# A change to a kernel

A Trainium2 kernel in raw Bass. Each change is traced through the code before it is run; then its result is given, and at the end why.

## The inputs

From the reference program:

~~~python
kernel_name = 'mk_conv_attn_hybrid_d2_conv_nhwc256_r4_9e0107'
~~~

The reference program's inputs, by name, type and shape:

~~~text
x: float32 [8, 56, 56, 64]
L0_conv_W1: float32 [32, 64, 4]
L0_conv_B1: float32 [32, 4]
L0_conv_G1: float32 [32, 4]
L0_conv_Be1: float32 [32, 4]
L0_conv_M1: float32 [32, 4]
L0_conv_V1: float32 [32, 4]
L0_conv_W2: float32 [32, 3, 3, 4, 4]
L0_conv_B2: float32 [32, 4]
L0_conv_G2: float32 [32, 4]
L0_conv_Be2: float32 [32, 4]
L0_conv_M2: float32 [32, 4]
L0_conv_V2: float32 [32, 4]
L0_conv_W3: float32 [32, 4, 64]
L0_conv_B3: float32 [32, 64]
L0_conv_G3: float32 [32, 64]
L0_conv_Be3: float32 [32, 64]
L0_conv_M3: float32 [32, 64]
L0_conv_V3: float32 [32, 64]
L1_attn_ln_gamma: float32 [64]
L1_attn_ln_beta: float32 [64]
L1_attn_f_in_proj_w: float32 [256, 64]
L1_attn_f_conv_w: float32 [128, 1, 4]
L1_attn_f_conv_b: float32 [128]
L1_attn_f_x_proj_w: float32 [48, 128]
L1_attn_f_dt_proj_w: float32 [128, 16]
L1_attn_f_dt_proj_b: float32 [128]
L1_attn_f_A_log: float32 [128, 16]
L1_attn_f_D: float32 [128]
L1_attn_f_out_proj_w: float32 [64, 128]
L1_attn_b_in_proj_w: float32 [256, 64]
L1_attn_b_conv_w: float32 [128, 1, 4]
L1_attn_b_conv_b: float32 [128]
L1_attn_b_x_proj_w: float32 [48, 128]
L1_attn_b_dt_proj_w: float32 [128, 16]
L1_attn_b_dt_proj_b: float32 [128]
L1_attn_b_A_log: float32 [128, 16]
L1_attn_b_D: float32 [128]
L1_attn_b_out_proj_w: float32 [64, 128]
L1_ffn_Wr: float32 [64, 8]
L1_ffn_br: float32 [8]
L1_ffn_ln_g: float32 [8, 64]
L1_ffn_ln_b: float32 [8, 64]
L1_ffn_W1: float32 [8, 64, 256]
L1_ffn_b1: float32 [8, 256]
L1_ffn_W2: float32 [8, 256, 64]
L1_ffn_b2: float32 [8, 64]
~~~

## The kernel

This version passes the check below. Parts that the changes do not touch are left out, as marked.

~~~python
import concourse.bass as bass
from concourse import mybir
from contextlib import ExitStack
F32 = mybir.dt.float32
BF16 = mybir.dt.bfloat16
ALU = mybir.AluOpType
ACT = mybir.ActivationFunctionType
AX = mybir.AxisListType
NB, HH, WW, C = 8, 56, 56, 64
TOK = HH * WW
ROWS = 8
CH = ROWS * WW
NCH = TOK // CH
# ... lines 14 to 19 left out
DI, DS, DR, TAPS = 128, 16, 16, 4
EX, HID = 8, 256
MT = EX * HID // 128
# ... lines 23 to 35 left out
STEPS = 2 * NCH
def build(nc, T):
    ctx = ExitStack()
    with ctx:
# ... lines 40 to 111 left out
        hs = sb("hs", [DI, 3, CH])
        cb = sb("cb", [DI, 3, CH])
        hc = sb("hc", [DI, 3, CH])
# ... lines 115 to 126 left out
        wb = hs
        xn32 = cb[0:C, :, :]
# ... lines 129 to 132 left out
        ps = [ctx.enter_context(nc.psum_tensor(f"ps{i}", [128, 512], F32)) for i in range(8)]
# ... lines 134 to 149 left out
        with nc.Block() as block:
# ... lines 151 to 178 left out
            def _(dve):
# ... lines 180 to 190 left out
                then(V.tensor_tensor(w2[:, :, :].rearrange("p t (a b) -> p t a b", b=PD),
                                     w2c[:, :, :].unsqueeze(2).to_broadcast(wide),
                                     quad_mask[:, :].unsqueeze(1).unsqueeze(3).to_broadcast(wide), ALU.mult))
                dve.wait_ge(s_pool, 5)
                then(V.tensor_tensor(bng[:, :], bng[:, :], bnv[:, :], ALU.mult))
                then(V.tensor_tensor(w3c[:, :], w3c[:, :], bng[:, 18:82], ALU.mult))
# ... lines 197 to 202 left out
                then(V.tensor_tensor(bnb[:, :], bnb[:, :], bng[:, 0:18], ALU.mult))
                then(V.tensor_tensor(bnb[:, :], bnb[:, :], bnbe[:, :], ALU.add))
                then(V.tensor_scalar(nb3[:, :], bnb[:, 2:18], -1.0, None, ALU.mult))
# ... lines 206 to 208 left out
                for d in range(2):
                    then(V.tensor_tensor(wx[d][:, :, :], wx[d][:, :, :], tapw[d][:, :, :], ALU.mult))
                dve.wait_ge(s_w3x, 16 * 6)
                wide = [96, ZT, 4, C]
                then(V.tensor_tensor(w3[:, :, :, :], w3x[:, :, :].unsqueeze(2).to_broadcast(wide),
                                     four_mask[:, :].unsqueeze(1).unsqueeze(3).to_broadcast(wide), ALU.mult))
                dve.wait_ge(s_act, 2)
                for d in range(2):
                    then(V.tensor_scalar(dvec[d][:, 3:3 + DS], dvec[d][:, 3:3 + DS], -1.0, None, ALU.mult))
# ... lines 218 to 221 left out
                for e in range(EX):
                    then(V.tensor_scalar(we1[:, 2 * e:2 * e + 2, :], we1[:, 2 * e:2 * e + 2, :],
                                         lng[:, e:e + 1], None, ALU.mult))
# ... lines 225 to 261 left out
        bb_ps, cb_ps, a_ok, cb_ok = sem("bb_ps"), sem("cb_ps"), sem("a_ok"), sem("cb_ok")
        bu_ok, h_ok, hc_ok, st_ok, y_acc = (sem(n) for n in ("bu_ok", "h_ok", "hc_ok", "st_ok", "y_acc"))
# ... lines 264 to 281 left out
        def norm_mean(link, src, i):
            V, st = nc.vector, stat[:, i]
            link(V.reduce_sum(st[:, 0, :], src, axis=AX.X))
            link(V.tensor_scalar(st[:, 0, :], st[:, 0, :], 1.0 / C, None, ALU.mult))
        def norm_var(link, src, xc, i):
            V, st = nc.vector, stat[:, i]
            link(V.tensor_tensor(xc, src, bc_last(st[:, 0, :], C), ALU.subtract))
            link(V.tensor_tensor(tmp[:, 2], xc, xc, ALU.mult))
            link(V.reduce_sum(st[:, 5, :], tmp[:, 2], axis=AX.X))
            link(V.tensor_scalar(st[:, 5, :], st[:, 5, :], 1.0 / C, None, ALU.mult))
            V.tensor_scalar(st[:, 1, :], st[:, 5, :], LN_EPS, None, ALU.add).then_inc(pw_req, 1)
        def norm_again(dve, link, i, pw_n):
            V, st = nc.vector, stat[:, i]
            dve.wait_ge(pw_done, pw_n + 1)
            link(V.tensor_tensor(st[:, 3, :], st[:, 5, :], st[:, 2, :], ALU.mult))
            link(V.tensor_tensor(st[:, 3, :], st[:, 3, :], st[:, 2, :], ALU.mult))
# ... lines 298 to 316 left out
        def keep_xT(c, bank):
            return nc.scalar.activation(xT[:, c % 2, :], bank[0:C, 0:CH], ACT.Copy)
# ... lines 319 to 365 left out
        with nc.Fori(0, NB) as img:
            with nc.Block() as block:
# ... lines 368 to 511 left out
                def _(act):
                    A = nc.scalar
# ... lines 514 to 521 left out
                    def evac_h2(c):
# ... lines 523 to 525 left out
                        A.activation(h2[:, c % 2, :], ps[2][:, 0:CH], ACT.Relu,
                                     bias=bnb[:, 1:2], scale=bng[:, 1:2])
                        A.activation(h2p[:, c % 2, 0, :], ps[2][:, 0:CH], ACT.Relu,
                                     bias=bnb[:, 1:2], scale=bng[:, 1:2]).then_inc(h2_p, 1)
                    def part(c, i):
                        act.wait_ge(h2_r, 2 * c + i)
                        A.activation(h2p[:, c % 2, i, :], sp[:, i, :], ACT.Copy).then_inc(h2_p, 1)
                    def evac_xn(c):
                        act.wait_ge(xn_ps, c + 1)
                        t0 = c * CH
                        A.activation(xn[0:C, 3 + t0:3 + t0 + CH], ps[0][0:C, 0:CH], ACT.Identity,
                                     bias=gb[:, 1:2], scale=gb[:, 0:1])
                        A.activation(xn[C:128, 2 + t0:2 + t0 + CH], ps[0][0:C, 0:CH], ACT.Identity,
                                     bias=gb[:, 1:2], scale=gb[:, 0:1]).then_inc(xn_sb, 1)
                    def rectify(c, m):
# ... lines 541 to 545 left out
                        A.activation(rz[:, (c * n + m) % 4, :], ps[4 + j % 4][:, 0:CH], ACT.Relu,
# ... lines 547 to 576 left out
                def _(dve):
# ... lines 578 to 599 left out
                    def tokens_out(c):
                        r, st = res[:, c * KT:(c + 1) * KT, :], stat[:, c % 2]
                        link(V.tensor_tensor(tmp[:, 1], tmp[:, 0], bc_last(st[:, 2, :], C), ALU.mult))
# ... lines 603 to 606 left out
                        V.tensor_tensor(xnt[:, c % 2, :, 0, :], tmp[:, 1], bc_last(st[:, 4, :], C), ALU.mult)\
# ... lines 608 to 635 left out
                        c, d, z = i // 4, (i // 2) % 2, i % 2
                        t0 = c * CH
                        if i >= 8:
                            pe.wait_ge(b_sb, i - 7)
                        bank = ps[i % 8][:, 0:CH]
                        if z:
                            nc.tensor.matmul(bank, wz[d][:, :], xn[0:C, t0 + 3:t0 + 3 + CH], start=True, stop=True)\
                                .then_inc(b_ps, 1)
                        else:
                            at = t0 + 3 * d
                            nc.tensor.matmul(bank, wx[d][:, 0, :], xn[:, at:at + CH], start=True, stop=False)
                            nc.tensor.matmul(bank, wx[d][:, 1, :], xn[:, at + 2:at + 2 + CH], start=False, stop=True)\
                                .then_inc(b_ps, 1)
                @block.scalar
                def _(act):
                    for i in range(2 * STEPS):
                        c, d, z = i // 4, (i // 2) % 2, i % 2
                        act.wait_ge(b_ps, i + 1)
                        if z:
                            nc.scalar.activation(zs[d][:, c * CH:(c + 1) * CH], ps[i % 8][:, 0:CH], ACT.Silu)\
                                .then_inc(b_sb, 1)
                        else:
                            nc.scalar.activation(u[d][:, c * CH:(c + 1) * CH], ps[i % 8][:, 0:CH], ACT.Silu,
                                                 bias=dvec[d][:, 0:1]).then_inc(b_sb, 1)
            def ucols(k):
                c = chunk_of(k)
                return u[k % 2][:, c * CH:(c + 1) * CH]
            POST_AT = 3
            with nc.Block() as block:
                @block.tensor
                def _(pe):
                    def prep_dt(k):
                        d = k % 2
                        if k >= 2:
                            pe.wait_ge(yz_ok, k - 1)
                        nc.tensor.matmul(ps[0][:, 0:CH], wdt[d][:, :], ucols(k), start=True, stop=True)\
                            .then_inc(dt_ps, 1)
                    def prep_bc(k):
                        d, c = k % 2, chunk_of(k)
                        if k:
                            pe.wait_ge(bcT_sb, k)
                        for j in range(KT):
                            last = nc.tensor.matmul(ps[1][0:TT, 32 * j:32 * j + 32],
                                                    u[d][:, c * CH + j * TT:c * CH + (j + 1) * TT], wbc[d][:, :],
                                                    start=True, stop=True)
                        last.then_inc(bc_ps, 1)
                    def prep_T(k):
                        pe.wait_ge(bc_tok, k + 1)
                        out = ps[1][0:96, 0:CH // 2].bitcast(BF16)
                        for j in range(KT):
                            last = nc.tensor.transpose(out[:, j * TT:(j + 1) * TT],
                                                       bct[:, j].rearrange("p a b -> p (a b)"), identb[0:TT, 0:TT])
                        last.then_inc(bcT_ps, 1)
                    def fold(g):
                        k, s = g // DS, g % DS
                        pe.wait_ge(hc_ok, g + 1)
                        if s == 0 and k >= 2:
                            pe.wait_ge(y_tok, k - 1)
                        bank = ps[2 if k % 2 == 0 else 7]
                        for j in range(KT):
                            last = nc.tensor.matmul(bank[0:TT, j * 128:(j + 1) * 128],
                                                    hc[:, g % 3, j * TT:(j + 1) * TT], ident[:, :], is_transpose=True,
                                                    start=(s == 0 and j == 0), stop=(s == DS - 1 and j == KT - 1),
                                                    skip_group_check=True)
                        last.then_inc(y_acc, 1)
                    def post(k):
                        pe.wait_ge(y_tok, k + 1)
                        if k + 1 < STEPS:
                            pe.wait_ge(dt_ok, k + 2)
                        for j in range(KT):
                            last = nc.tensor.transpose(ps[0][:, j * TT:(j + 1) * TT], ytok[:, j * 128:(j + 1) * 128],
                                                       ident[0:TT, 0:TT])
                        last.then_inc(yT_ps, 1)
                    prep_dt(0)
                    prep_bc(0)
                    prep_T(0)
                    G = STEPS * DS
                    for g in range(G):
                        k, s = g // DS, g % DS
                        if s == 0:
# ... lines 716 to 722 stand in the diff
                                         start=True, stop=True).then_inc(cb_ps, 1)
                        if g >= 3:
                            fold(g - 3)
                        if s == POST_AT + 1 and k:
                            post(k - 1)
                        if s == 7 and k + 1 < STEPS:
                            prep_bc(k + 1)
                        if s == 8 and k + 1 < STEPS:
                            prep_dt(k + 1)
                        if s == 12 and k + 1 < STEPS:
                            prep_T(k + 1)
                    for g in range(G - 3, G):
                        fold(g)
                    post(STEPS - 1)
                @block.scalar
                def _(act):
                    A = nc.scalar
                    A.preload_act_table_set("natural_log_exp_and_others")
                    def soft_exp(k):
                        act.wait_ge(dt_x, k + 1)
                        A.activation(sp[:, 1, :], sp[:, 0, :], ACT.Exp).then_inc(dt_e, 1)
                    def soft_y(k):
                        act.wait_ge(dt_e, k + 1)
                        A.activation(sp[:, 2, :], sp[:, 1, :], ACT.Copy, bias=1.0).then_inc(dt_y, 1)
                    def soft_ln(k):
                        act.wait_ge(dt_y, k + 1)
                        A.activation(sp[:, 3, :], sp[:, 2, :], ACT.Ln).then_inc(dt_l, 1)
                    def copy_bc(k):
                        act.wait_ge(bcT_ps, k + 1)
                        A.activation(bc3[0:96, k % 2, :], ps[1][0:96, 0:CH // 2].bitcast(BF16), ACT.Copy)\
                            .then_inc(bcT_sb, 1)
                    soft_exp(0)
                    soft_y(0)
                    soft_ln(0)
                    copy_bc(0)
                    G = STEPS * DS
                    for g in range(G):
                        k, s = g // DS, g % DS
                        if s == 0:
                            act.wait_ge(dt_ok, k + 1)
                        if g >= 3:
# ... lines 764 to 773 stand in the diff
                                .then_inc(y_tok, 1)
                        if k + 1 < STEPS:
                            if s == 10:
                                soft_exp(k + 1)
                            if s == 11:
                                soft_y(k + 1)
                            if s == 12:
                                soft_ln(k + 1)
                            if s == 13:
                                copy_bc(k + 1)
                    act.wait_ge(y_acc, G)
                    A.activation(ytok[:, :], ps[2 if (STEPS - 1) % 2 == 0 else 7][0:TT, :], ACT.Copy)\
                        .then_inc(y_tok, 1)
                @block.vector
                def _(dve):
                    V = nc.vector
                    def soft_x(k):
                        dve.wait_ge(dt_ps, k + 1)
                        if k >= 2:
                            dve.wait_ge(gated, k - 1)
                        V.tensor_scalar(sp[:, 0, :], ps[0][:, 0:CH], dvec[k % 2][:, 1:2], DT_CLAMP, ALU.add, ALU.min)\
                            .then_inc(dt_x, 1)
                    def soft_rest(k):
                        dve.wait_ge(dt_y, k + 1)
                        V.scalar_tensor_tensor(sp[:, 1, :], sp[:, 2, :], -1.0, sp[:, 1, :], ALU.add, ALU.subtract)\
                            .then_inc(dt_r, 1)
                    def soft_max(k):
                        dve.wait_ge(dt_s, k + 1)
                        V.scalar_tensor_tensor(dtv[:, k % 2, :], ps[0][:, 0:CH], dvec[k % 2][:, 1:2], sp[:, 3, :],
                                               ALU.add, ALU.max).then_inc(dt_ok, 1)
                    def soft_sub(k):
                        dve.wait_ge(dt_l, k + 1)
                        dve.wait_ge(dt_r, k + 1)
                        V.tensor_tensor(sp[:, 3, :], sp[:, 3, :], sp[:, 1, :], ALU.subtract).then_inc(dt_s, 1)
                    def soft_u(k):
                        dve.wait_ge(dt_ok, k + 1)
                        V.tensor_tensor(dtu[:, k % 2, :], dtv[:, k % 2, :], ucols(k), ALU.mult).then_inc(dtu_ok, 1)
                    def split_bc(k, i):
                        if i == 0:
                            dve.wait_ge(bc_ps, k + 1)
                            if k:
                                dve.wait_ge(bcT_ps, k)
                        else:
                            dve.wait_ge(bc_part, 4 * k + i)
                        src = tile4(ps[1], 2 * DS)
                        if i == 0:
                            V.tensor_copy(bct[:, :, 0, :], src).then_inc(bc_part, 1)
                        elif i == 1:
                            V.tensor_tensor(bcr[:, :, :], src, bct[:, :, 0, :], ALU.subtract).then_inc(bc_part, 1)
                        elif i == 2:
                            V.tensor_copy(bct[:, :, 1, :], bcr[:, :, :]).then_inc(bc_part, 1)
                        elif i == 3:
                            V.tensor_tensor(bcr[:, :, :], bcr[:, :, :], bct[:, :, 1, :], ALU.subtract)\
                                .then_inc(bc_part, 1)
                        else:
                            V.tensor_copy(bct[:, :, 2, :], bcr[:, :, :]).then_inc(bc_tok, 1)
                    def y_plus_ud(k):
                        dve.wait_ge(yT_ps, k + 1)
                        V.scalar_tensor_tensor(sp[:, 0, :], ucols(k), dvec[k % 2][:, 2:3], ps[0][:, 0:CH],
                                               ALU.mult, ALU.add).then_inc(yz_ok, 1)
                    def bu(g):
                        k = g // DS
                        dve.wait_ge(bb_ps, g + 1)
                        if g % DS == 0:
                            dve.wait_ge(dtu_ok, k + 1)
                        if g >= 3:
                            dve.wait_ge(h_ok, g - 2)
                        V.tensor_tensor(dBu[:, g % 3, :], ps[3 + g % 2][:, 0:CH], dtu[:, k % 2, :], ALU.mult)\
                            .then_inc(bu_ok, 1)
                    def scan(g):
                        s, d = g % DS, (g // DS) % 2
# ... lines 845 to 855 stand in the diff
                        if s == 8:
                            soft_x(k)
                        if s == 9:
                            split_bc(k, 3)
                        if s == 11:
                            soft_rest(k)
                        if s == 12:
                            soft_sub(k)
                        if s == 13:
                            soft_max(k)
                        if s == 14:
                            soft_u(k)
                    def prepare_after(k, s):
                        if s == 7:
                            split_bc(k, 1)
                        if s == 8:
                            split_bc(k, 2)
                        if s == 9:
                            split_bc(k, 4)
                    V.memset(state[:, :, :], 0.0).then_inc(st0, 1)
                    dve.wait_ge(st0, 1)
                    soft_x(0)
                    for i in range(5):
                        split_bc(0, i)
                    soft_rest(0)
                    soft_sub(0)
                    soft_max(0)
                    soft_u(0)
                    G = STEPS * DS
                    bu(0)
                    for g in range(G):
# ... lines 887 to 892 stand in the diff
                            prepare_before(k + 1, s)
# ... lines 894 to 899 stand in the diff
                    P = nc.gpsimd
                    G = STEPS * DS
                    def gate(k):
                        c = chunk_of(k)
                        z = zs[k % 2][:, c * CH:(c + 1) * CH]
                        pool.wait_ge(yz_ok, k + 1)
                        P.tensor_tensor(z, z, sp[:, 0, :], ALU.mult).then_inc(gated, 1)
                    for g in range(G):
                        k, s, d = g // DS, g % DS, (g // DS) % 2
# ... lines 909 to 918 stand in the diff
            with nc.Block() as block:
                @block.tensor
                def _(pe):
                    def outp(c):
                        if c >= 4:
                            pe.wait_ge(o_rd, c - 3)
                        for j in range(KT):
                            t0 = c * CH + j * TT
                            for d in range(2):
                                last = nc.tensor.matmul(ps[3 + c % 4][0:TT, j * C:(j + 1) * C], zs[d][:, t0:t0 + TT],
                                                        wo[d][:, :], start=(d == 0), stop=(d == 1))
                        last.then_inc(o_ps, 1)
                    def tokens_T(c):
                        pe.wait_ge(d_tok, c + 1)
                        if c:
                            pe.wait_ge(dT_sb, c)
                            pe.wait_ge(dp_r, 2 * c - 1)
                        for j in range(KT):
                            last = nc.tensor.transpose(ps[2][:, j * TT:(j + 1) * TT],
                                                       xnt[:, c % 2, j].rearrange("p a b -> p (a b)"),
                                                       ident[0:TT, 0:TT])
                        last.then_inc(dT_ps, 1)
                    def logits(c):
                        pe.wait_ge(dT_sb, c + 1)
                        for j in range(KT):
                            last = nc.tensor.matmul(ps[7][0:TT, (c * KT + j) * EX:(c * KT + j + 1) * EX],
                                                    xn32[:, c % 2, j * TT:(j + 1) * TT], wr[:, :],
                                                    start=True, stop=True)
                        last.then_inc(lg_ps, 1)
                    for c in range(3):
                        outp(c)
                    for c in range(NCH):
                        tokens_T(c)
                        if c + 3 < NCH:
                            outp(c + 3)
                        logits(c)
                @block.scalar
                def _(act):
                    for c in range(NCH):
                        act.wait_ge(dT_ps, c + 1)
                        A = nc.scalar
                        cols = slice(c * CH, (c + 1) * CH)
                        A.activation(tok_parts[:, 0, cols], ps[2][:, 0:CH], ACT.Copy).then_inc(dp_a, 1)
                        A.activation(tok_parts[0:C, 1, cols], ps[2][0:C, 0:CH], ACT.Copy)
                        if c >= 2:
                            act.wait_ge(lg_ps, c - 1)
                        A.activation(xn32[:, c % 2, :], ps[2][0:C, 0:CH], ACT.Copy).then_inc(dT_sb, 1)
                        act.wait_ge(dp_r, 2 * c + 1)
                        A.activation(tok_parts[C:128, 0, cols], hc[C:128, 0, :], ACT.Copy).then_inc(dp_a, 1)
                        act.wait_ge(dp_r, 2 * c + 2)
                        A.activation(tok_parts[C:128, 1, cols], hc[C:128, 1, :], ACT.Copy).then_inc(dp_a, 1)
                @block.gpsimd
                def _(pool):
                    for c in range(NCH):
                        i = c % 2
                        pool.wait_ge(pw_req, 2 * NCH + 2 * c + 1)
                        nc.gpsimd.tensor_tensor(stat[:, i, 2, :], stat[:, i, 1, :], half_pow[0:TT, 0:KT], ALU.pow)\
                            .then_inc(pw_done, 1)
                        pool.wait_ge(pw_req, 2 * NCH + 2 * c + 2)
                        nc.gpsimd.tensor_tensor(stat[:, i, 4, :], stat[:, i, 3, :], half_pow[0:TT, 0:KT], ALU.pow)\
                            .then_inc(pw_done, 1)
                @block.vector
                def _(dve):
                    V = nc.vector
                    link = linker(dve, d_ch)
                    def residual(c):
                        r = res[:, c * KT:(c + 1) * KT, :]
                        dve.wait_ge(o_ps, c + 1)
                        V.tensor_tensor(r, tile4(ps[3 + c % 4], C), r, ALU.add).then_inc(o_rd, 1)
                        dve.wait_ge(o_rd, c + 1)
                        norm_mean(link, r, c % 2)
                    def normalised(c):
                        link(V.tensor_tensor(tmp[:, 1], tmp[:, 0], bc_last(stat[:, c % 2, 2, :], C), ALU.mult))
                    def tokens(c):
                        st = stat[:, c % 2]
                        dve.wait_ge(pw_done, 2 * NCH + 2 * c + 2)
                        if c >= 2:
                            dve.wait_ge(dT_ps, c - 1)
                        V.tensor_tensor(xnt[:, c % 2, :, 0, :], tmp[:, 1], bc_last(st[:, 4, :], C), ALU.mult)
                        V.tensor_tensor(xnt[:, c % 2, :, 1, :], tmp[:, 1], bc_last(st[:, 4, :], C), ALU.mult)\
                            .then_inc(d_tok, 1)
                        link(V.tensor_tensor(sq2[:, c * KT:(c + 1) * KT], st[:, 3, :], st[:, 4, :], ALU.mult))
                    def remainder_hi(c):
# ... lines 1002 to 1005 left out
                        V.tensor_tensor(hc[C:128, 0, :], ps[2][C:128, 0:CH], tok_parts[C:128, 0, cols], ALU.subtract)\
                            .then_inc(dp_r, 1)
                    def remainder_mid(c):
# ... lines 1009 to 1011 left out
                        V.tensor_tensor(hc[C:128, 1, :], hc[C:128, 0, :], tok_parts[C:128, 0, cols], ALU.subtract)\
# ... lines 1013 to 1042 left out
            with nc.Block() as block:
                G = NCH * MT
                @block.tensor
                def _(pe):
# ... lines 1047 to 1055 left out
                    def down(g):
                        P = g // 4
                        pe.wait_ge(g_ok, g + 2)
                        if g % 4 == 0 and P >= 2:
                            pe.wait_ge(ye_dve, P - 1)
                        for i in range(2):
                            m = ORDER[(g + i) % MT]
                            last = nc.tensor.matmul(ps[3 + P % 2][C * i:C * i + C, 0:CH], we2[:, m, :],
# ... lines 1064 to 1098 left out
                    for g in range(0, G, 2):
                        c, m = g // MT, g % MT
                        down(g)
                        if g + 4 < G:
# ... lines 1103 to 1105 left out
                        if g + 5 < G:
# ... lines 1107 to 1112 left out
                def _(act):
                    A = nc.scalar
                    def read_bank6(q):
                        what, of = BANK6[q][1:]
                        act.wait_ge(wb_ps, q + 1)
                        if what == "parts":
                            out = A.activation(wT[:, of % 2, :], ps[6][0:3 * EX, 0:CH // 2].bitcast(BF16), ACT.Copy)
                        elif what == "pair":
                            if of >= 3:
                                act.wait_ge(ye_dve, of - 2)
                            out = A.activation(wb[:, of % 3, :], ps[6][:, 0:CH], ACT.Copy)
# ... lines 1124 to 1128 left out
                    for g in range(G):
# ... lines 1130 to 1133 left out
                        A.activation(hg[:, g % 4, :], ps[UP[g % 4]][:, 0:CH], ACT.Gelu, bias=be1[:, m:m + 1])\
                            .then_inc(g_ok, 1)
                        if g == 3:
                            act.wait_ge(e_req, 1)
                            A.activation(l1[:, 4, :], l1[:, 3, :], ACT.Exp).then_inc(e_ok, 1)
# ... lines 1139 to 1143 left out
                def _(dve):
# ... lines 1145 to 1157 left out
                    link(V.tensor_tensor(L, ps[7][0:TT, 0:NT * EX].rearrange("p (n e) -> p n e", e=EX),
                                         bc_last(sq2[:, :], EX), ALU.mult))
                    link(V.tensor_tensor(L, L, br[:, :].unsqueeze(1).to_broadcast([TT, NT, EX]), ALU.add))
                    def top(src, sel, m):
                        link(V.reduce_max(m, src, axis=AX.X))
                        link(V.tensor_tensor(eq, src, bc_last(m, EX), ALU.is_equal))
                        link(V.tensor_tensor(cand, eq, rk, ALU.mult))
# ... lines 1165 to 1167 left out
                    link(V.scalar_tensor_tensor(t8, s1, -FAR, L, ALU.mult, ALU.add))
# ... lines 1169 to 1173 left out
                    link(V.tensor_tensor(l1[:, 6, :], l1[:, 4, :], l1[:, 5, :], ALU.mult))
                    link(V.tensor_tensor(s1, s1, bc_last(l1[:, 5, :], EX), ALU.mult))
                    link(V.tensor_tensor(s2, s2, bc_last(l1[:, 6, :], EX), ALU.mult))
# ... lines 1177 to 1182 left out
                    for P in range(NCH * PAIRS):
                        c, p = P // PAIRS, P % PAIRS
                        dve.wait_ge(dn, 2 * P + 2)
                        dve.wait_ge(wb_sb, read_out("pair", P))
# ... lines 1187 to 1189 left out
                        if p and P > 1:
                            dve.wait_ge(ye_sum, (PAIRS - 1) * c + p - 1)
                        V.scalar_tensor_tensor(y if p else total, ps[3 + P % 2][:, 0:CH], be2[:, p:p + 1],
                                               wb[:, P % 3, :], ALU.add, ALU.mult).then_inc(ye_dve, 1)
                        if p:
                            dve.wait_ge(ye_dve, P + 1)
# ... lines 1196 to 1225 left out
def _layouts(np, I):
# ... lines 1227 to 1244 left out
    L["bng"] = np.concatenate([wide("G"), rows("G")], axis=1)
# ... lines 1246 to 1290 left out
~~~

## The check

Each version is built for the chip and then run in the instruction-level simulator with its race detector on. The run must end, and the outputs must be finite and agree with the reference within bounds. A version can fail by a data race, a semaphore race, a deadlock, NaN or inf, wrong values, a read of memory that it has not written, or a refusal by the build. The simulator fills memory that was never written with NaN and refuses most reads of bytes that still belong to an earlier tile.

## Change 1, to the kernel above

~~~diff
--- before.py
+++ after.py
@@ -716,7 +716,7 @@
                             pe.wait_ge(bcT_sb, k + 1)
                         if g >= 2:
                             pe.wait_ge(bu_ok, g - 1)
-                            pe.wait_ge(cb_ok, g - 1)
+                            pe.wait_ge(hc_ok, g - 1)
                         nc.tensor.matmul(ps[3 + g % 2][:, 0:CH], pick[:, s, :], bc3[:, k % 2, :], start=True, stop=True)\
                             .then_inc(bb_ps, 1)
                         nc.tensor.matmul(ps[5 + g % 2][:, 0:CH], pick[:, DS + s, :], bc3[:, k % 2, :],
@@ -764,10 +764,6 @@
                             act.wait_ge(h_ok, g - 2)
                         A.activation(dA[:, g % 3, :], dtv[:, k % 2, :], ACT.Exp, scale=dvec[k % 2][:, 3 + s:4 + s])\
                             .then_inc(a_ok, 1)
-                        act.wait_ge(cb_ps, g + 1)
-                        if g >= 3:
-                            act.wait_ge(hc_ok, g - 2)
-                        A.activation(cb[:, g % 3, :], ps[5 + g % 2][:, 0:CH], ACT.Copy).then_inc(cb_ok, 1)
                         if s == POST_AT and k:
                             act.wait_ge(y_acc, DS * k)
                             A.activation(ytok[:, :], ps[2 if (k - 1) % 2 == 0 else 7][0:TT, :], ACT.Copy)\
@@ -845,11 +841,18 @@
                         dve.wait_ge(bu_ok, g + 1)
                         dve.wait_ge(a_ok, g + 1)
                         if g >= 3:
-                            dve.wait_ge(hc_ok, g - 2)
+                            dve.wait_ge(st_ok, g - 2)
                         if g >= 2 * DS:
                             dve.wait_ge(st_ok, g - 2 * DS + 1)
                         V.tensor_tensor_scan(rev(hs[:, g % 3, :], d), rev(dA[:, g % 3, :], d), rev(dBu[:, g % 3, :], d),
                                              state[:, d, s:s + 1], ALU.mult, ALU.add).then_inc(h_ok, 1)
+                    def by_c(g):
+                        dve.wait_ge(h_ok, g + 1)
+                        dve.wait_ge(cb_ps, g + 1)
+                        if g >= 3:
+                            dve.wait_ge(y_acc, g - 2)
+                        V.tensor_tensor(hc[:, g % 3, :], ps[5 + g % 2][:, 0:CH], hs[:, g % 3, :], ALU.mult)\
+                            .then_inc(hc_ok, 1)
                     def prepare_before(k, s):
                         if s == 7:
                             split_bc(k, 0)
@@ -887,6 +890,8 @@
                         k, s = g // DS, g % DS
                         if g + 1 < G:
                             bu(g + 1)
+                        if g:
+                            by_c(g - 1)
                         if s == POST_AT + 3 and k:
                             y_plus_ud(k - 1)
                         if k + 1 < STEPS:
@@ -894,6 +899,7 @@
                         scan(g)
                         if k + 1 < STEPS:
                             prepare_after(k + 1, s)
+                    by_c(G - 1)
                     y_plus_ud(STEPS - 1)
                 @block.gpsimd
                 def _(pool):
@@ -909,10 +915,6 @@
                         pool.wait_ge(h_ok, g + 1)
                         at = 0 if d else CH - 1
                         P.tensor_copy(state[:, d, s:s + 1], hs[:, g % 3, at:at + 1]).then_inc(st_ok, 1)
-                        pool.wait_ge(cb_ok, g + 1)
-                        if g >= 3:
-                            pool.wait_ge(y_acc, g - 2)
-                        P.tensor_tensor(hc[:, g % 3, :], hs[:, g % 3, :], cb[:, g % 3, :], ALU.mult).then_inc(hc_ok, 1)
                         if s == POST_AT + 3 and k:
                             gate(k - 1)
                     gate(STEPS - 1)
~~~

### Trace

1. The diff, hunk by hunk.
 - PE loop, `g >= 2`: `pe.wait_ge(cb_ok, g - 1)` becomes `pe.wait_ge(hc_ok, g - 1)`. It guards the matmuls into `ps[3 + g % 2]` and `ps[5 + g % 2]`.
 - ACT loop: the `cb` copy out of `ps[5 + g % 2]` goes, with its waits on `cb_ps` and `hc_ok` and its increment of `cb_ok`.
 - DVE `scan`: for `g >= 3` the wait `hc_ok >= g - 2` becomes `st_ok >= g - 2`, guarding `hs[:, g % 3, :]`.
 - DVE: new `by_c(g)` multiplies `ps[5 + g % 2]` by `hs[:, g % 3, :]` into `hc[:, g % 3, :]` and increments `hc_ok`.
 - DVE loop: `by_c(g - 1)` goes after `bu(g + 1)` and before `scan(g)`; `by_c(G - 1)` comes after the loop.
 - Pool loop: the multiply into `hc` goes, with its waits on `cb_ok` and `y_acc` and its increment of `hc_ok`. The `state` copy and `st_ok` stay.

2. Operands of the new instruction. `by_c` has one fp32 PSUM input, `ps[5 + g % 2][:, 0:CH]`, one SBUF input and an SBUF output. CH is 8 * 56 = 448 columns, 1792 bytes, inside a 2 KiB bank. The Trainium skill's PSUM page allows a VectorE instruction at most one tensor input from PSUM, and there is exactly one. `bu` has the same form with `ps[3 + g % 2]` and `dtu`. The shapes are all [128, 448], so the instruction is legal.

3. Who writes what `by_c` reads? `hs` slot g % 3 is written by `scan(g)`, and `dve.wait_ge(h_ok, g + 1)` covers that write. The bank is written by the PE's second matmul, and `dve.wait_ge(cb_ps, g + 1)` covers it. Both inputs exist under those names before the read.

4. Is the `hc` slot free when `by_c(g)` writes it? For g = 3 the slot is 0, last read by `fold(0)`, which increments `y_acc` to 1. `by_c(3)` waits for `y_acc >= 1`. For g = 4 the wait is `y_acc >= 2`, after `fold(1)`. The write after read is ordered, as it was on the Pool.

5. Is the `hs` slot free when `scan(g)` rewrites it? The readers of slot g % 3 are the Pool's copy at g - 3 and `by_c(g - 3)`. The Pool's read is closed by `st_ok >= g - 2`. `by_c(g - 3)` stands in DVE iteration g - 2, before `scan(g)`. Its completion is also implied by the PE: `scan(g)` comes after `bu(g + 1)`, whose `bb_ps >= g + 2` is reached only after the PE saw `hc_ok >= g`. For the last g, where no `bu(g + 1)` exists, `bu(g)` from the previous trip implies `hc_ok >= g - 1`, which still includes `by_c(g - 3)`. No race appears there.

6. That step relies on a chain that must also be able to advance. On the DVE, trip g is `bu(g + 1)`, then `by_c(g - 1)`, then `scan(g)`. Does `bu(g + 1)` need something that `by_c(g - 1)` produces?
 - `bu(g)` begins with `dve.wait_ge(bb_ps, g + 1)`, so `bu(g + 1)` needs `bb_ps >= g + 2`, which is the PE's trip g + 1.
 - On trip g + 1 >= 2 the PE runs `pe.wait_ge(bu_ok, g)` and `pe.wait_ge(hc_ok, g)` before the matmul that increments `bb_ps`.
 - `hc_ok >= g` needs `by_c(0)` to `by_c(g - 1)`.

 So on paper `bu(g + 1)` needs `by_c(g - 1)`, which comes after it in the DVE's stream.

7. First trips with values, all three semaphores counted from zero for the first image.
 - Before the loop, `bu(0)` waits for `bb_ps >= 1`. PE trip 0 has no `g >= 2` waits, so `bb_ps` = 1, `cb_ps` = 1, and `bu_ok` becomes 1.
 - DVE trip 0: `bu(1)` waits for `bb_ps >= 2`. PE trip 1 also skips the `g >= 2` waits, so `bb_ps` = 2 and `bu_ok` = 2. `if g:` is false, so no `by_c` runs. `scan(0)` gives `h_ok` = 1.
 - DVE trip 1: `bu(2)` waits for `bb_ps >= 3`.
 - PE trip 2: `bu_ok >= 1` holds. `hc_ok >= 1` is required, and `hc_ok` is 0, because `by_c(0)` is behind `bu(2)` on DVE trip 1.

 The PE waits for the DVE's `by_c(0)`, and the DVE waits for the PE's third `bb_ps`. Neither can move.

8. Can another increment of `hc_ok` release the PE? The diff deletes the Pool's `.then_inc(hc_ok, 1)`; the printed block has only `by_c` left as a producer. `fold` only waits on `hc_ok`. A spare increment would also have released `fold(0)` too early in the passing version, where `hc_ok >= g + 1` means slot g is written. Can the queue start `by_c(0)` past `bu(2)`? The skill's PSUM page calls the VectorE queue strict FIFO, and the wait for `bb_ps` precedes it in the same stream. Nothing breaks the cycle.

9. Why the old form did not close this loop: `cb_ok` came from ACT, which needed `cb_ps`, and for `g >= 3` `hc_ok >= g - 2`. At PE trip 2 it needed `cb_ok >= 1`, which ACT could give with no DVE instruction after `bu(2)`. The new wait puts its producer behind its own consumer.

10. Remaining places. Removing ACT's copy leaves `dA` guarded by `h_ok >= g - 2`. The Pool keeps `h_ok >= g + 1` before its copy. `cb` is no longer written in this block, and no printed line of the block reads it. `by_c(G - 1)` after the loop would supply the last `fold`, but that point is not reached.

11. Weighing. Steps 2 to 5 find no illegal operand, unwritten read or unordered access. Steps 6 to 8 find a cycle between PE trip 2 and DVE trip 1, with fixed counts, that holds on every schedule of the first image. The forecast is a hang: PE stopped at `hc_ok >= 1`, DVE at `bb_ps >= 3`.

Verdict before the run: it deadlocks (chance of passing: 2 in 100).

### Result

The version deadlocked.

~~~text
DeadlockException: Deadlock detected!
simulate(): machine quiescent with 34 timeline(s) still parked — deadlock:
  core 0 I-2181: parked on SemWait { wait: SyncWait { sync_type: semaphore, id: 161, ant_name: Some("hc_ok"), wait_mode: sem_ge_imm, wait_value: Some(1), wait_reg: None }, receive_overhead_ns: 29 }
  core 0 I-4468: parked on SemWait { wait: SyncWait { sync_type: semaphore, id: 160, ant_name: Some("h_ok"), wait_mode: sem_ge_imm, wait_value: Some(2), wait_reg: None }, receive_overhead_ns: 8 }
[cut]
~~~

## Trying a fix

Step 7 found it: `hc_ok` at 1 is PE trip 2, whose `by_c(0)` stands behind `bu(2)`. `h_ok` at 2 needs `scan(1)`, also behind it; Pool trip 1 and ACT trip 4 both wait so. The repair puts `by_c(g - 1)` before `bu(g + 1)`.

~~~diff
--- before.py
+++ after.py
@@ -889,8 +889,8 @@
                     for g in range(G):
                         k, s = g // DS, g % DS
+                        if g:
+                            by_c(g - 1)
                         if g + 1 < G:
                             bu(g + 1)
-                        if g:
-                            by_c(g - 1)
                         if s == POST_AT + 3 and k:
                             y_plus_ud(k - 1)
~~~

`by_c(g - 1)` now needs only `scan(g - 1)`, PE trip g - 1 and, from g = 4, `fold(g - 4)` in that same PE trip. Its `hc_ok` = g then releases PE trip g + 1 for `bu(g + 1)`. Slot reuse stays ordered by `y_acc`, `st_ok` and the `bb_ps` chain. The remaining risk is a left-out line that still relies on `cb` or `cb_ok`; no printed wait shows one. Chance of passing: 91 in 100.

The patched version passed the check.

The run confirms that the new order ends the deadlock and that the check finds no race or wrong value; the patched version was not run on a chip. The patch cures the fault and keeps the whole change. It gives up having `bu(g + 1)` in the DVE stream between `scan(g - 1)` and `by_c(g - 1)`: `bu(g + 1)` now also stands behind the `cb_ps` and `y_acc` waits of `by_c`.

## Why change 1 failed

The deciding rule, from the code, is that a wait may not depend on an increment queued behind an instruction that needs a result placed after that wait. Before the change, ACT's `cb_ok` freed the bank without the DVE having to pass `bu(g + 1)`. A chip would hang too: the Trainium skill's hang guide lists unsatisfiable semaphore waits as a cause. No chip run was made.

The trace in hindsight. The trace's forecast of a hang was right. Steps 6 and 7 decided it, and they hold. Step 8 rests on the skill's strict FIFO for VectorE, with which the result agrees. Step 7 assumes counts from zero at the first image; the lines that set or reset the semaphores are left out.

The pass of the patched version bears on steps 2, 4 and 5, since `by_c` and its waits, and the `st_ok` wait of `scan`, remain there unchanged. The chain of step 5 also remains: PE trip g + 1 still waits for `hc_ok >= g` before it raises `bb_ps` to g + 2, so it covers `by_c(g - 3)`.

To carry over. When a wait is changed to another semaphore, or the increment that it counts moves to another engine, check that the increment is not queued behind an instruction that needs a result placed after that wait. Run the first trip where the wait applies with real counts.
